# A change to a kernel

A Trainium2 kernel in raw Bass. Each change is traced through the code before it is run; then its result is given, and at the end why.

## The inputs

From the reference program:

~~~python
kernel_name = 'mk_perceiver_d1_seqx_r2_4ba89f'
~~~

The reference program's inputs, by name, type and shape:

~~~text
x: float32 [2, 512, 512]
ctx_1024: float32 [2, 8192, 512]
L0_attn_Wq: float32 [512, 512]
L0_attn_Wkv: float32 [512, 128]
L0_attn_Wo: float32 [512, 512]
L0_attn_norm_w: float32 [512]
L0_attn_norm_b: float32 [512]
L0_attn_out_norm_w: float32 [512]
L0_attn_out_norm_b: float32 [512]
L0_ffn_router_w: float32 [8, 512]
L0_ffn_w_gate: float32 [8, 1024, 512]
L0_ffn_w_up: float32 [8, 1024, 512]
L0_ffn_w_down: float32 [8, 512, 1024]
~~~

## The kernel

This version passes the check below. Parts that the changes do not touch are left out, as marked.

~~~python
from contextlib import ExitStack
import concourse.bass as bass
from concourse import mybir
F32 = mybir.dt.float32
F32R = mybir.dt.float32r
ALU = mybir.AluOpType
ACT = mybir.ActivationFunctionType
AX_X = mybir.AxisListType.X
P = 128
EPS = 1e-5
JITTER = 2.0 * 0.01
LOWEST = -3.0e38
def build(nc, x, ctxN_in, ctxT_in, Wq, Wkv, Wo, norm_w, norm_b, out_norm_w, out_norm_b, routerT, gate_upT, downT, out):
    B, S, D = x.shape
    L = ctxN_in.shape[1]
    E, NF = gate_upT.shape[:2]
    DH = Wkv.shape[1] // 2
    HEADS = Wq.shape[1] // DH
    SCALE = float(DH) ** -0.5
    KD = D // P
    NT = B * S // P
    TB = NT // B
    NC = L // P
    T = B * S
    PAIRS = HEADS // 2
    UNITS = HEADS * TB
    assert B == 2 and D == 512 and S == 512 and DH == 64 and KD == TB and NC % 4 == 0 and NF == 8
# ... lines 28 to 32 left out
    with ExitStack() as top:
        def sem(name):
            return top.enter_context(nc.semaphore(name))
        def sb(scope, name, shape, dt=F32):
            return scope.enter_context(nc.sbuf_tensor(name, shape, dt))
        def split_sb(scope, name, shape):
            return sb(scope, name + "_hi", shape, F32R), sb(scope, name + "_lo", shape, F32R)
        bank = [top.enter_context(nc.psum_tensor(f"bank{i}", [P, 512], F32)) for i in range(8)]
# ... lines 41 to 48 stand in the diff
        x_res = sb(top, "x_res", [P, NT, D])
        xT_hi, xT_lo = split_sb(top, "xT", [P, KD, T])
        xn = sb(top, "xn", [P, TB, D])
        ident = sb(top, "ident", [P, P])
# ... lines 53 to 56 left out
        NORMS = ("a", "b", "b2", "c", "y")
# ... lines 58 to 60 left out
        rstd = {n: sb(top, f"rstd_{n}", [P, NT]) for n in NORMS}
# ... lines 62 to 79 left out
        y_sb = wo_raw
# ... lines 81 to 83 left out
        wq_hi, wq_lo = split_sb(w1, "wq", [P, KD, D])
        wkv_hi, wkv_lo = split_sb(w1, "wkv", [P, KD, 2 * DH])
# ... lines 86 to 91 left out
        nb_row = sb(ab, "nb_row", [P, D])
        ow_row = sb(ab, "ow_row", [P, D])
        ob_row = sb(ab, "ob_row", [P, D])
# ... lines 95 to 105 left out
        q_o = sb(b_, "q_o", [P, PAIRS, 2, S], F32R)
        kT_hi, kT_lo = split_sb(b_, "kT", [P, S])
        vT = activated[:, 0, :]
        vp_hi, vp_lo = split_sb(b_, "vp", [P, TB, 3, DH])
        neg_max = sb(b_, "neg_max", [P, B * UNITS])
        row_sum = sb(b_, "row_sum", [P, B * UNITS])
        row_inv = sb(b_, "row_inv", [P, B * UNITS])
# ... lines 113 to 115 left out
        dnT_hi, dnT_lo = split_sb(c_, "dnT", [P, NF, D])
        hT_hi, hT_lo = split_sb(c_, "hT", [P, NF, T])
# ... lines 118 to 121 left out
        w_loaded, small_loaded = sem("w_loaded"), sem("small_loaded")
        norm_stat = {n: sem(f"norm_{n}_stat") for n in NORMS}
        norm_var = {n: sem(f"norm_{n}_var") for n in NORMS}
# ... lines 125 to 131 stand in the diff
        xT_lo_done = {n: sem(f"xT_{n}_lo") for n in "abc"}
        ctxT_loaded = [sem("ctxT_loaded0"), sem("ctxT_loaded1")]
        ctxN_loaded = [sem("ctxN_loaded0"), sem("ctxN_loaded1")]
        ctxT_hi_done, ctxT_lo_done = sem("ctxT_hi_done"), sem("ctxT_lo_done")
        ctxN_hi_done, ctxN_lo_done = sem("ctxN_hi_done"), sem("ctxN_lo_done")
        x1_done, gelu_done, hid_done = sem("x1_done"), sem("gelu_done"), sem("hid_done")
        hidT_hi_done, hidT_lo_done = sem("hidT_hi_done"), sem("hidT_lo_done")
# ... lines 139 to 145 stand in the diff
        pv_done, oT_hi_done, oT_lo_done = sem("pv_done"), sem("oT_hi_done"), sem("oT_lo_done")
        y_begun, y_done, y_copied, self_added = sem("y_begun"), sem("y_done"), sem("y_copied"), sem("self_added")
        gu_loaded = [sem("gu_loaded0"), sem("gu_loaded1")]
# ... lines 149 to 158 left out
        def f32(ap):
            return ap.bitcast(F32)
        def quarters(b):
# ... lines 162 to 192 stand in the diff
        block = top.enter_context(nc.Block())
        @block.sync
        def _(sp):
# ... lines 196 to 198 left out
            for t in range(TB):
                sp.dma_start(x_res[:, t, :], x_dram[:, t, :]).then_inc(x_loaded[t], 16)
            load_ctx(0, 0)
            sp.dma_start(x_res[:, TB:NT, :], x_dram[:, TB:NT, :]).then_inc(x_rest_loaded, 16)
# ... lines 203 to 206 left out
            for row, w in ((nw_row, norm_w), (nb_row, norm_b), (ow_row, out_norm_w), (ob_row, out_norm_b)):
                sp.dma_start(row[:], w.rearrange("(a d) -> a d", a=1).broadcast_to([P, D])).then_inc(small_loaded, 16)
            sp.dma_start(rw_raw[:], routerT.rearrange("(c p) e -> p c e", p=P)).then_inc(small_loaded, 16)
# ... lines 210 to 220 left out
            def load_down(e, k, first=False):
                if not first:
                    sp.wait_ge(dnT_lo_done, NF * e + 2 * k - 2)
                sp.dma_start(down_raw[:, 2 * (k % 2):2 * (k % 2) + 2, :],
                             downT_pairs[bass.ds(NF // 2 * e + k, 1)].rearrange("a p c d -> p (a c) d")).then_inc(down_loaded[k % 2], 16)
            sp.wait_ge(proj_done, USES * B)
# ... lines 227 to 239 left out
            for t in range(NT):
                sp.wait_ge(combined, NT * (E - 1) + t + 1)
                sp.dma_start(out_dram[:, t, :], x_res[:, t, :]).then_inc(stored, 16)
            sp.wait_ge(stored, 16 * NT)
        @block.gpsimd
        def _(pool):
            nc.gpsimd.memset(ident[:], 0.0).then_inc(const_ready, 1)
# ... lines 247 to 252 left out
            def power(n, g):
                pool.wait_ge(norm_var[n], g + 1)
                tiles = slice(group(n, g).start, group(n, g).stop)
                nc.gpsimd.tensor_tensor(rstd[n][:, tiles], var_eps[n][:, tiles], neg_half[:, 0:len(group(n, g))],
                                        ALU.pow).then_inc(norm_rstd[n], 1)
            def ctx_lo(g, k):
                pool.wait_ge(ctxN_hi_done, g + 1)
                nc.gpsimd.tensor_tensor(ctxN_lo[:, k % 2, :], ctxN_raw[:, (k // 2) % 2, k % 2, :],
                                        f32(ctxN_hi[:, k % 2, :]), ALU.subtract).then_inc(ctxN_lo_done, 1)
            def weight_lo(k):
# ... lines 263 to 265 left out
                nc.gpsimd.tensor_tensor(lo[:, c, :], raw[:, c, :], f32(hi[:, c, :]), ALU.subtract).then_inc(w_lo_done, 1)
                if k == 2 * KD - 1:
                    pool.wait_ge(w_hi_done, 2 * KD + 1)
                    nc.gpsimd.tensor_tensor(wkv_lo[:], wkv_raw[:], f32(wkv_hi[:]), ALU.subtract).then_inc(w_lo_done, 1)
# ... lines 270 to 274 left out
            with pool.Fori(1, NC // 4) as i:
                for k in range(4):
                    ctx_lo(4 * i + k, k)
            for k in range(9):
                ctx_lo(NC + k, k)
                if k == 2:
                    power("b", 0)
                if k == 4:
# ... lines 283 to 290 stand in the diff
            for w in (vp_hi, vp_lo):
# ... lines 292 to 313 stand in the diff
                    pool.wait_ge(inv_done, v + 1)
# ... lines 315 to 328 stand in the diff
        def _(act):
            def xT_hi_tile(n, t, banks):
                act.wait_ge(xn_turned[n], t + 1)
                nc.scalar.activation(xT_hi[:, :, tile_cols(t)], quarters(banks[t % len(banks)]), ACT.Copy).then_inc(xT_hi_done[n], 1)
            for t in range(TB):
                xT_hi_tile("a", t, bank)
            def ctxT_hi_step(g, k, landed, first=False):
# ... lines 336 to 338 left out
                nc.scalar.activation(ctxT_hi[:, k % 2], ctxT_raw[:, (k // 2) % 2, :, tile_cols(k % 2)],
                                     ACT.Copy).then_inc(ctxT_hi_done, 1)
            def gelu_step(g, k, first=False):
                act.wait_ge(x1_done, g + 1)
                if not first:
                    act.wait_ge(hid_done, g - 1)
                nc.scalar.activation(activated[:, k % 2, :], X1[k % 2][:, :], ACT.Gelu_apprx_tanh).then_inc(gelu_done, 1)
            def hid_hi_step(g, k, first=False):
                act.wait_ge(hid_done, g + 1)
                if not first:
                    act.wait_ge(cross_done, g - 1)
                nc.scalar.activation(hidT_hi[:, k % 2, :], hid[:, k % 2, :], ACT.Copy).then_inc(hidT_hi_done, 1)
            def weight_hi(k):
# ... lines 352 to 355 left out
                nc.scalar.activation(hi[:, c, :], raw[:, c, :], ACT.Copy).then_inc(w_hi_done, 1)
                if k == 2 * KD - 1:
                    nc.scalar.activation(wkv_hi[:], wkv_raw[:], ACT.Copy).then_inc(w_hi_done, 1)
# ... lines 359 to 368 left out
            for b in range(B):
                g0 = b * NC
                for k in range(HEAD_STEPS):
                    for t in CTX_TURN[b].get(k, ()):
# ... lines 373 to 376 left out
                with act.Fori(HEAD_STEPS // 4, NC // 4 - 1) as i:
                    for k in range(4):
                        cross_step(4 * i + (g0 + k), k, 16 * i + landed_at(g0 + k + 2))
                for k in range(NC - 4, NC):
                    last = b == B - 1
                    cross_step(g0 + k, k, landed_at(g0 + k + 2), ahead2=not last or k < NC - 2, ahead1=not last or k < NC - 1)
            def guT_hi_step(m, slot, landed, free=None):
                act.wait_ge(gu_loaded[slot], landed)
                if free is not None:
                    act.wait_ge(up_done, free)
# ... lines 387 to 411 stand in the diff
                    act.wait_ge(y_done, TB * b + t + 1)
                    if b == 1:
                        act.wait_ge(self_added, t + 1)
                    nc.scalar.activation(y_sb[:, t, :], Y_OF[b][t][:, :], ACT.Copy).then_inc(y_copied, 1)
            def normalised(n, i, tile, done):
                act.wait_ge(norm_shift[n], 1)
# ... lines 418 to 430 stand in the diff
                        w, i, h = v - SPLIT_LAG, (u - SPLIT_LAG) % TB, (u - SPLIT_LAG) // TB
                        act.wait_ge(prob_turned, w + 1)
                        if HEADS * b + h >= 2:
                            act.wait_ge(pv_done, HEADS * b + h - 1)
                        nc.scalar.activation(probT_hi[:, h % 2, :, tile_cols(i)], quarters(TURN[w % 2]),
                                             ACT.Copy).then_inc(probT_hi_done, 1)
# ... lines 437 to 442 left out
                    t = tile_at(u, (B2_SHIFT_AT, Y_SHIFT_AT)[b] + 1, 1)
                    if t is not None and b == 0:
# ... lines 445 to 451 stand in the diff
                        xT_hi_tile("bc"[b], (TB, 0)[b] + t, NORM_BANKS)
                    p = pair_out(u)
                    if p is not None:
                        act.wait_ge(pv_done, HEADS * b + 2 * p + 2)
                        nc.scalar.activation(q_o[:, p, 0, :], HEAD_OUT[p % 2][:, :], ACT.Copy).then_inc(oT_hi_done, 1)
# ... lines 457 to 460 left out
                    if b == 1 and u == UNITS:
                        nc.scalar.activation(rw[:, :, 0, :], rw_raw[:], ACT.Copy).then_inc(rw_hi_done, 1)
                        for m in range(2):
                            guT_hi_step(m, m, 16)
            def dnT_hi_step(e, c, landed, first):
# ... lines 466 to 468 left out
                nc.scalar.activation(dnT_hi[:, c, :], down_raw[:, c % 4, :], ACT.Copy).then_inc(dnT_hi_done, 1)
# ... lines 470 to 474 left out
            def hT_hi_step(c, s, n, v):
                act.wait_ge(act_done, v + 1)
                nc.scalar.activation(hT_hi[:, c, s * S:(s + 1) * S], hid[:, n % 2, :], ACT.Copy).then_inc(hT_hi_done, 1)
            def expert(e, first, last):
                for n, (c, s) in enumerate(hidden_order(first)):
                    v = 2 * NF * e + n
                    k = n - NF if first else n // 2
# ... lines 482 to 494 stand in the diff
                        nc.scalar.activation(r_exp[:], r_gap[:], ACT.Exp, scale=-1.0).then_inc(route_exp, 1)
            y_copy(1)
# ... lines 497 to 501 left out
        def _(dve):
# ... lines 503 to 505 left out
            def stat_end(n, g):
                tiles = group(n, g)
                dve.wait_ge(norm_stat[n], tiles.start + tiles.stop)
                for t in tiles:
                    V.bn_aggr(mv[n][:, t, :], stats[n][:, t, :]).then_inc(norm_stat[n], 1)
                dve.wait_ge(norm_stat[n], 2 * tiles.stop)
                tiles = slice(tiles.start, tiles.stop)
                V.tensor_scalar_add(var_eps[n][:, tiles], mv[n][:, tiles, 1], EPS).then_inc(norm_var[n], 1)
            def shift_tiles(n, g):
                dve.wait_ge(norm_rstd[n], g + 1)
                tiles = slice(group(n, g).start, group(n, g).stop)
                V.scalar_tensor_tensor(shift[n][:, tiles], mv[n][:, tiles, 0], -1.0, rstd[n][:, tiles],
                                       ALU.mult, ALU.mult).then_inc(norm_shift[n], 1)
            def norm_tile(n, t, done):
                V.tensor_scalar(xn[:, t % TB, :], x_res[:, t, :], mv[n][:, t, 0:1], rstd[n][:, t:t + 1],
                                ALU.subtract, ALU.mult).then_inc(done, 1)
            def xT_lo_tile(n, t, banks):
                dve.wait_ge(xT_hi_done[n], t + 1)
                V.tensor_tensor(xT_lo[:, :, tile_cols(t)], quarters(banks[t % len(banks)]), f32(xT_hi[:, :, tile_cols(t)]),
                                ALU.subtract).then_inc(xT_lo_done[n], 1)
            def b_first(b, t):
                norm_tile("b", TB * b + t, b_plain)
            def b_second_stat(b, t):
                dve.wait_ge(b_plain, TB * b + t + 1)
                stat_tile("b2", xn[:, t, :], TB * b + t)
            def b_scale(t):
                V.scalar_tensor_tensor(xn[:, t, :], xn[:, t, :], mv["b2"][:, t, 0:1], nw_row[:],
                                       ALU.subtract, ALU.mult).then_inc(b_scaled, 1)
            def b_last(t):
                dve.wait_ge(b_scaled, t + 1)
                V.scalar_tensor_tensor(xn[:, t, :], xn[:, t, :], rstd["b2"][:, t:t + 1], nb_row[:],
                                       ALU.mult, ALU.add).then_inc(xn_ready["b"], 1)
# ... lines 538 to 548 left out
            def ctxT_lo_step(g, k):
                dve.wait_ge(ctxT_hi_done, g + 1)
                V.tensor_tensor(ctxT_lo[:, k % 2], ctxT_raw[:, (k // 2) % 2, :, tile_cols(k % 2)], f32(ctxT_hi[:, k % 2]),
                                ALU.subtract).then_inc(ctxT_lo_done, 1)
# ... lines 553 to 557 left out
            def hid_step(g, k, first=False):
# ... lines 559 to 561 left out
                V.tensor_tensor(hid[:, k % 2, :], X1[k % 2][:, :], activated[:, k % 2, :], ALU.mult).then_inc(hid_done, 1)
            def hid_lo_step(g, k):
                dve.wait_ge(hidT_hi_done, g + 1)
                V.tensor_tensor(hidT_lo[:, k % 2, :], hid[:, k % 2, :], f32(hidT_hi[:, k % 2, :]),
                                ALU.subtract).then_inc(hidT_lo_done, 1)
# ... lines 567 to 579 left out
            def b_norm_part(k):
                tiles = range(TB)
                if k == 1:
                    for t in tiles:
                        dve.wait_ge(cross_added, t + 1)
# ... lines 585 to 594 left out
                elif k == 4:
                    dve.wait_ge(small_loaded, 16 * 5)
# ... lines 597 to 614 left out
            for b in range(B):
                g0 = b * NC
                if b == 1:
                    dve.wait_ge(cross_done, NC)
                    for t in range(TB):
                        xt = x_res[:, t, :]
                        V.tensor_tensor(xt, ACC[t][:, :], xt, ALU.add).then_inc(cross_added, 1)
                for k in range(HEAD_STEPS):
                    for t in CTX_TURN[b].get(k, ()):
# ... lines 624 to 626 left out
                with dve.Fori(HEAD_STEPS // 4, NC // 4 - 1) as i:
                    for k in range(4):
                        cross_step(4 * i + (g0 + k), k, 16 * i + landed_at(g0 + k + 1))
                for k in range(NC - 4, NC):
                    last = b == B - 1
                    cross_step(g0 + k, k, landed_at(g0 + k + 1), ahead2=not last or k < NC - 2, ahead1=not last or k < NC - 1)
            def guT_lo_step(m, slot):
                dve.wait_ge(guT_hi_done, m + 1)
                V.tensor_tensor(guT_lo[:, slot], gu_raw[:, slot], f32(guT_hi[:, slot]), ALU.subtract).then_inc(guT_lo_done, 1)
# ... lines 636 to 654 stand in the diff
                    if t == 0:
                        dve.wait_ge(cross_done, B * NC)
                    xt = x_res[:, TB + ADD_ORDER[t], :]
                    V.tensor_tensor(xt, ACC[ADD_ORDER[t]][:, :], xt, ALU.add).then_inc(cross_added, 1)
                t = tile_at(u, B_STAT_AT, 1)
                if t is not None:
                    dve.wait_ge(cross_added, TB + t + 1)
                    stat_tile("b", x_res[:, TB + ADD_ORDER[t], :], TB + ADD_ORDER[t])
                if u == B_STAT_AT + TB:
                    stat_end("b", 1)
                t = tile_at(u, B_FIRST_AT, 1)
                if t is not None:
# ... lines 667 to 670 left out
                t = tile_at(u, B2_STAT_AT, 1)
                if t is not None:
                    b_second_stat(1, t)
                if u == B2_STAT_AT + TB:
# ... lines 675 to 680 stand in the diff
                    dve.wait_ge(y_copied, t + 1)
                    stat_tile("y", y_sb[:, t, :], t)
                if u == Y_STAT_AT + TB:
# ... lines 684 to 694 stand in the diff
                    if t == 0:
                        dve.wait_ge(norm_rstd["c"], 1)
                        dve.wait_ge(xn_turned["b"], NT)
                    norm_tile("c", t, xn_ready["c"])
# ... lines 699 to 705 stand in the diff
                        dve.wait_ge(sim_done, v + 1)
                        V.tensor_reduce(neg_max[:, v:v + 1], SIM[u % 3][:, :], AX_X, ALU.max, negate=True).then_inc(max_done, 1)
# ... lines 708 to 710 left out
                    if 0 <= u - SPLIT_LAG < UNITS:
                        w, i, h = v - SPLIT_LAG, (u - SPLIT_LAG) % TB, (u - SPLIT_LAG) // TB
# ... lines 713 to 721 stand in the diff
                    p = pair_out(u - 1)
                    if p is not None:
                        dve.wait_ge(oT_hi_done, PAIRS * b + p + 1)
                        V.tensor_tensor(q_o[:, p, 1, :], HEAD_OUT[p % 2][:, :], f32(q_o[:, p, 0, :]),
                                        ALU.subtract).then_inc(oT_lo_done, 1)
                    if b == 0 and u == UNITS:
                        k_lo(1)
                    if b == 1 and u == UNITS:
                        dve.wait_ge(rw_hi_done, 1)
                        V.tensor_tensor(rw[:, :, 1, :], rw_raw[:], f32(rw[:, :, 0, :]), ALU.subtract).then_inc(rw_lo_done, 1)
                        for m in range(2):
                            guT_lo_step(m, m)
# ... lines 734 to 737 left out
            def route_parts():
                step = [0]
                def then(ins):
                    step[0] += 1
                    ins.then_inc(route_step, 1)
                    dve.wait_ge(route_step, step[0])
# ... lines 744 to 778 left out
            def hidden_step(c, s, n, v, first):
# ... lines 780 to 783 left out
                V.tensor_tensor(hid[:, n % 2, :], UP[n % 2][:, :], activated[:, n % 2, :], ALU.mult).then_inc(act_done, 1)
                dve.wait_ge(hT_hi_done, v + 1)
                V.tensor_tensor(hT_lo[:, c, s * S:(s + 1) * S], hid[:, n % 2, :],
                                f32(hT_hi[:, c, s * S:(s + 1) * S]), ALU.subtract).then_inc(hT_lo_done, 1)
            def last_norm_part(n):
                tiles = range(TB, NT)
                if n == 0:
                    for t in tiles:
                        dve.wait_ge(y_copied, t + 1)
                        stat_tile("y", y_sb[:, t % TB, :], t)
                    stat_end("y", 1)
                elif n == 1:
                    for t in tiles:
                        V.scalar_tensor_tensor(y_sb[:, t % TB, :], y_sb[:, t % TB, :], mv["y"][:, t, 0:1], ow_row[:],
                                               ALU.subtract, ALU.mult).then_inc(y_scaled, 1)
                elif n == 2:
# ... lines 800 to 818 stand in the diff
                        norm_tile("c", t, xn_ready["c"])
            def expert(e, first, last):
                for n, (c, s) in enumerate(hidden_order(first)):
                    v = 2 * NF * e + n
                    k = n - NF if first else n // 2
                    if first and n == NORM_TURN:
                        for t in range(TB, NT):
                            xT_lo_tile("c", t, Y_OF[1])
                    if first and n == LOGITS_AT:
# ... lines 828 to 840 stand in the diff
                    elif n % 2 == 1 and not (last and k + 2 >= NF):
                        guT_lo_step(NF * e + (NF + k + 2), k % 2)
# ... lines 843 to 846 left out
                for t in range(NT):
                    dve.wait_ge(down_done, NT * e + (t + 1))
                    xt = x_res[:, t, :]
                    V.scalar_tensor_tensor(xt, DOWN_OUT[t % 2][:, :], expert_w[:, t:t + 1], xt,
                                           ALU.mult, ALU.add).then_inc(combined, 1)
# ... lines 852 to 856 left out
        def _(pe):
            def product(out_ap, pairs, start=True, stop=True):
                n = len(pairs)
                for i, ((l_hi, l_lo), (r_hi, r_lo)) in enumerate(pairs):
                    nc.tensor.matmul(out_ap, l_lo, r_hi, start=start and i == 0, stop=False)
                    nc.tensor.matmul(out_ap, l_hi, r_lo, start=False, stop=False)
                    last = nc.tensor.matmul(out_ap, l_hi, r_hi, start=False, stop=stop and i == n - 1)
                return last
            def turn(dst, src):
                for i in range(4):
                    last = nc.tensor.transpose(dst[:, tile_cols(i)], src[:, tile_cols(i)], ident[:])
                return last
            def xn_turn(n, t, banks):
                pe.wait_ge(xn_ready[n], t + 1)
                if t >= len(banks):
                    pe.wait_ge(xT_lo_done[n], t - len(banks) + 1)
                turn(banks[t % len(banks)], xn[:, t % TB, :]).then_inc(xn_turned[n], 1)
            def xT_cols(c, lo, n):
                return xT_hi[:, c, lo:lo + n], xT_lo[:, c, lo:lo + n]
# ... lines 876 to 879 left out
            def x1_step(b, g, k, first=False):
                pe.wait_ge(ctxT_lo_done, g + 1)
                if not first:
                    pe.wait_ge(hid_done, g - 1)
                product(X1[k % 2][:, :],
                        [((ctxT_hi[:, k % 2, c, :], ctxT_lo[:, k % 2, c, :]), xT_cols(c, b * S, S))
                         for c in range(KD)]).then_inc(x1_done, 1)
            def cross_out(g, k, start, stop):
                pe.wait_ge(hidT_lo_done, g + 1)
                pe.wait_ge(ctxN_lo_done, g + 1)
                for t in range(TB):
                    last = product(ACC[t][:, :],
                                   [((hidT_hi[:, k % 2, tile_cols(t)], hidT_lo[:, k % 2, tile_cols(t)]),
                                     (ctxN_hi[:, k % 2, :], ctxN_lo[:, k % 2, :]))], start=start, stop=stop)
# ... lines 894 to 913 stand in the diff
                    x1_step(b, g + 1, k + 1, first)
                if b == 1 and start:
                    pe.wait_ge(cross_added, TB)
                cross_out(g, k, start, stop)
            x1_step(0, 0, 0, first=True)
            for b in range(B):
                g0 = b * NC
                for k in range(HEAD_STEPS):
                    for t in CTX_TURN[b].get(k, ()):
                        xn_turn("ab"[b], t, TURN)
                    cross_step(b, g0 + k, k, start=(k == 0), first=(b == 0 and k == 0))
                with pe.Fori(HEAD_STEPS // 4, NC // 4 - 1) as i:
                    for k in range(4):
                        cross_step(b, 4 * i + (g0 + k), k)
                for k in range(NC - 4, NC - 1):
                    cross_step(b, g0 + k, k)
                if b == 0:
                    pe.wait_ge(xT_lo_done["a"], NT)
                    cross_step(1, g0 + NC - 1, NC - 1, stop=True)
# ... lines 933 to 941 stand in the diff
                    last = product(Y_OF[b][t][:, :],
                                   [((q_o[:, p, 0, tile_cols(t)], q_o[:, p, 1, tile_cols(t)]), (wo_hi[:, p, :], wo_lo[:, p, :]))
                                    for p in range(PAIRS - 1)], stop=False)
                last.then_inc(y_begun, 1)
            def y_end(b):
                pe.wait_ge(oT_lo_done, PAIRS * (b + 1))
                p = PAIRS - 1
                for t in range(TB):
                    product(Y_OF[b][t][:, :],
                            [((q_o[:, p, 0, tile_cols(t)], q_o[:, p, 1, tile_cols(t)]), (wo_hi[:, p, :], wo_lo[:, p, :]))],
                            start=False).then_inc(y_done, 1)
            pe.wait_ge(pads_zero, 4)
            for b in range(B):
                for u in range(PIPE):
                    v = UNITS * b + u
# ... lines 957 to 969 stand in the diff
                        nc.tensor.matmul(SIM[u % 3][:, :], q, kT_lo[:], start=True, stop=False)
                        nc.tensor.matmul(SIM[u % 3][:, :], q, kT_hi[:], start=False, stop=True).then_inc(sim_done, 1)
                    if u >= OUT_LAG:
                        h, j = (u - OUT_LAG) // TB, (u - OUT_LAG) % TB
                        if j == 0:
                            pe.wait_ge(probT_lo_done, TB * (HEADS * b + h + 1))
                            n = PAIRS * b + h // 2
# ... lines 977 to 979 left out
                        last = product(HEAD_OUT[(h // 2) % 2][:, :],
                                       [((vp_hi[:, j, pad].rearrange("p a d -> p (a d)"),
                                          vp_lo[:, j, pad].rearrange("p a d -> p (a d)")),
                                         (probT_hi[:, h % 2, j, :], probT_lo[:, h % 2, j, :]))],
                                       start=h % 2 == 0 and j == 0, stop=h % 2 == 1 and j == TB - 1)
                        if j == TB - 1:
                            last.then_inc(pv_done, 1)
                    if 0 <= u - TURN_LAG < UNITS:
                        w = v - TURN_LAG
                        pe.wait_ge(prob_done, w + 1)
# ... lines 990 to 1001 stand in the diff
                    if b == 0 and u == UNITS + 3:
                        v_turn(1)
                if b == 0:
                    q_pair(1, 0)
                else:
# ... lines 1007 to 1014 stand in the diff
                    pe.wait_ge(act_done, v - 1)
                for kind, bank_of, done in ((0, GATE, gate_done), (1, UP, up_done)):
                    product(bank_of[n % 2][:, :],
                            [((guT_hi[:, slot, kind, j, :], guT_lo[:, slot, kind, j, :]), xT_cols(j, s * S, S))
                             for j in range(KD)]).then_inc(done, 1)
            def expert(e, first, last):
                for n, (c, s) in enumerate(hidden_order(first)):
                    if first:
                        if n == NORM_TURN:
                            pe.wait_ge(y_copied, NT)
                            for t in range(TB, NT):
                                xn_turn("c", t, Y_OF[1])
                        if n == LOGITS_AT:
                            pe.wait_ge(xT_lo_done["c"], NT)
                            pe.wait_ge(rw_lo_done, 1)
                            for half in range(2):
                                for j in range(KD):
# ... lines 1032 to 1034 left out
                                    last = nc.tensor.matmul(TURN[half][0:2 * E, :], both, x_hi, start=False, stop=(j == KD - 1))
                                last.then_inc(logits_done, 1)
                        if n == LOGITS_AT + 1:
                            pe.wait_ge(logits_copied, 2)
                            for t in range(NT):
                                last = nc.tensor.transpose(TURN[0][:, 2 * E * t:2 * E * (t + 1)], logitT[:, tile_cols(t)],
                                                           ident[0:2 * E, 0:2 * E])
                            last.then_inc(logits_turned, 1)
                        pe.wait_ge(guT_lo_done, n + 1)
                    elif n % 2 == 0:
                        pe.wait_ge(guT_lo_done, NF * e + (NF + c + 1))
                    slot = n % 2 if first else c % 2
                    hidden(e, n, slot, s, first)
                for t in range(NT):
                    if t == 0:
                        pe.wait_ge(dnT_lo_done, NF * e + NF)
                        pe.wait_ge(hT_lo_done, 2 * (NF * e + NF) - 1)
                    if t == TB:
                        pe.wait_ge(hT_lo_done, 2 * (NF * e + NF))
                    if not (first and t < 2):
                        pe.wait_ge(combined, NT * e + (t - 1))
                    product(DOWN_OUT[t % 2][:, :],
                            [((hT_hi[:, c, tile_cols(t)], hT_lo[:, c, tile_cols(t)]), (dnT_hi[:, c, :], dnT_lo[:, c, :]))
                             for c in range(NF)]).then_inc(down_done, 1)
# ... lines 1059 to 1093 left out
~~~

## The check

Each version is built for the chip and then run in the instruction-level simulator with its race detector on. The run must end, and the outputs must be finite and agree with the reference within bounds. A version can fail by a data race, a semaphore race, a deadlock, NaN or inf, wrong values, a read of memory that it has not written, or a refusal by the build. The simulator fills memory that was never written with NaN and refuses most reads of bytes that still belong to an earlier tile.

## Change 1, to the kernel above

~~~diff
--- before.py
+++ after.py
@@ -41,8 +41,8 @@
         TURN = bank[0:2]
         X1, ACC = bank[2:4], bank[4:8]
         SIM, HEAD_OUT = bank[2:4] + bank[6:7], bank[4:6]
-        PROJ_OF = ([bank[0], bank[1], bank[0], bank[7], bank[7], bank[7]],
-                   [bank[7], bank[6], bank[7], bank[6], bank[7], bank[7]])
+        K_BANK, V_BANK = (bank[0], bank[7]), (bank[1], bank[6])
+        Q_BANK = ((bank[2], bank[4], bank[5], bank[7]), (bank[7], bank[4], bank[5], bank[7]))
         NORM_BANKS = bank[7:8]
         Y_OF = (bank[2:4] + bank[0:2], bank[0:2] + bank[6:8])
         GATE, UP, DOWN_OUT = bank[2:4], bank[4:6], bank[6:8]
@@ -125,7 +125,7 @@
         norm_rstd = {n: sem(f"norm_{n}_rstd") for n in NORMS}
         norm_shift = {n: sem(f"norm_{n}_shift") for n in ("b2", "y")}
         b_plain, b_scaled, b_weighted = sem("norm_b_plain"), sem("norm_b_scaled"), sem("norm_b_weighted")
-        y_scaled, y_weighted, y_normed = sem("norm_y_scaled"), sem("norm_y_weighted"), sem("norm_y_done")
+        y_scaled, y_weighted, x_biased = sem("norm_y_scaled"), sem("norm_y_weighted"), sem("x_biased")
         xn_ready = {n: sem(f"xn_{n}_ready") for n in "abc"}
         xn_turned = {n: sem(f"xn_{n}_turned") for n in "abc"}
         xT_hi_done = {n: sem(f"xT_{n}_hi") for n in "abc"}
@@ -139,7 +139,7 @@
         cross_done, cross_added = sem("cross_done"), sem("cross_added")
         w_hi_done, w_lo_done, pads_zero = sem("w_hi_done"), sem("w_lo_done"), sem("pads_zero")
         proj_done, proj_hi_done, proj_lo_done = sem("proj_done"), sem("proj_hi_done"), sem("proj_lo_done")
-        vT_done = sem("vT_done")
+        vT_done, v_turned, v_hi_done, v_lo_done = sem("vT_done"), sem("v_turned"), sem("v_hi_done"), sem("v_lo_done")
         sim_done, max_done, exp_done = sem("sim_done"), sem("max_done"), sem("exp_done")
         inv_done, prob_done = sem("inv_done"), sem("prob_done")
         prob_turned, probT_hi_done, probT_lo_done = sem("prob_turned"), sem("probT_hi_done"), sem("probT_lo_done")
@@ -162,31 +162,34 @@
             return b[:, :].rearrange("p (c q) -> p c q", c=4)
         def tile_cols(t):
             return slice(t * P, (t + 1) * P)
-        USES = 2 + PAIRS
-        LOS = 2 + 1 + 2 * PAIRS
+        USES = 1 + PAIRS
+        LOS = 2 + 2 * PAIRS
+        def split_to(p):
+            return 2 + 2 * (p + 1)
         TURN_LAG, SPLIT_LAG = 5, 4
         OUT_LAG = SPLIT_LAG + TB + 2
         PIPE = UNITS + OUT_LAG
         def pair_out(u):
             w = u - OUT_LAG + 1
             return w // (2 * TB) if w >= 0 and w % (2 * TB) == 2 * TB - 1 else None
-        ADD_AT, B_STAT_AT, B_FIRST_AT, B2_STAT_AT, B2_SHIFT_AT = 0, 1, 8, 9, 16
-        Y_STAT_AT, Y_SHIFT_AT, C_STAT_AT, C_NORM_AT = 0, 7, 12, 25
-        TURN_AT = (21, 27)
-        Q_AT = ({1: 4, 2: 10, 3: 16}, {2: 3, 3: 8})
+        ADD_AT, B_STAT_AT, B_FIRST_AT, B2_STAT_AT, B2_SHIFT_AT, B_BIAS_AT = 0, 1, 7, 8, 15, 19
+        Y_STAT_AT, Y_SHIFT_AT, Y_ADD_AT, C_STAT_AT, C_NORM_AT = 4, 11, 15, 16, 26
+        X_BIAS_AT = 22
+        TURN_AT = (22, 29)
+        Q_AT = {1: 2, 2: 4, 3: 10}
         def tile_at(u, first, every):
             t = (u - first) // every
             return t if u >= first and (u - first) % every == 0 and t < TB else None
-        ADD_ORDER = (2, 3, 0, 1)
-        def q_at(b, u):
-            return [p for p in Q_AT[b] if Q_AT[b][p] == u]
+        ADD_ORDER = (2, 0, 1, 3)
+        def q_at(u):
+            return [p for p in Q_AT if Q_AT[p] == u]
         def group(n, g):
             if n == "a":
                 return (range(0, TB // 2), range(TB // 2, TB), range(TB, NT))[g]
             return range(TB * g, TB * g + TB)
         def hidden_order(e_first):
             return [(c, s) for s in range(2) for c in range(NF)] if e_first else [(c, s) for c in range(NF) for s in range(2)]
-        NORM_TURN, LOGITS_AT, ROUTE_AT = NF - 1, NF, NF + 1
+        NORM_TURN, LOGITS_AT, ROUTE_AT = NF - 2, NF, NF + 1
         CTX_TURN = ({5: (TB, TB + 1), 6: (TB + 2, TB + 3)}, {6: (0, 1), 7: (2, 3)})
         def landed_at(g):
             return 16 * (g // 4 + 1)
@@ -283,8 +286,14 @@
                     power("b2", 0)
                 if k >= 1:
                     weight_lo(k - 1)
+            def x_bias(t):
+                pool.wait_ge(b_plain, t + 1)
+                nc.gpsimd.tensor_tensor(x_res[:, t, :], x_res[:, t, :], ob_row[:], ALU.add).then_inc(x_biased, 1)
+            pool.wait_ge(small_loaded, 16 * 5)
             for k in range(9, 12):
                 ctx_lo(NC + k, k)
+                x_bias(k - 9)
+            x_bias(TB - 1)
             with pool.Fori(NC // 4 + 3, B * NC // 4) as i:
                 for k in range(4):
                     ctx_lo(4 * i + k, k)
@@ -292,22 +301,11 @@
                 for side in (0, 2):
                     nc.gpsimd.memset(f32(w[:, :, side, :]), 0.0).then_inc(pads_zero, 1)
             def b_weight(t):
-                if t == 0:
-                    pool.wait_ge(small_loaded, 16 * 5)
                 pool.wait_ge(b_scaled, TB + t + 1)
                 nc.gpsimd.tensor_tensor(xn[:, t, :], xn[:, t, :], nw_row[:], ALU.mult).then_inc(b_weighted, 1)
-            def b_bias(t):
-                pool.wait_ge(b_weighted, t + 1)
-                nc.gpsimd.tensor_tensor(xn[:, t, :], xn[:, t, :], nb_row[:], ALU.add).then_inc(xn_ready["b"], 1)
             def y_weight(t):
                 pool.wait_ge(y_scaled, t + 1)
                 nc.gpsimd.tensor_tensor(y_sb[:, t, :], y_sb[:, t, :], ow_row[:], ALU.mult).then_inc(y_weighted, 1)
-            def y_bias(t):
-                pool.wait_ge(y_weighted, t + 1)
-                nc.gpsimd.tensor_tensor(y_sb[:, t, :], y_sb[:, t, :], ob_row[:], ALU.add).then_inc(y_normed, 1)
-            def y_add(t):
-                pool.wait_ge(y_normed, t + 1)
-                nc.gpsimd.tensor_tensor(x_res[:, t, :], x_res[:, t, :], y_sb[:, t, :], ALU.add).then_inc(self_added, 1)
             for b in range(B):
                 for u in range(UNITS):
                     v = UNITS * b + u
@@ -315,14 +313,15 @@
                     p = prob[:, v % SLOTS, :]
                     nc.gpsimd.tensor_tensor(p, p, row_inv[:, v:v + 1].broadcast_to([P, S]), ALU.mult).then_inc(prob_done, 1)
                     for n, at in ((("b", B_STAT_AT + TB), ("b2", B2_STAT_AT + TB)),
-                                  (("y", Y_STAT_AT + TB), ("c", C_STAT_AT + 3 * TB - 2)))[b]:
+                                  (("y", Y_STAT_AT + TB), ("c", C_STAT_AT + 2 * TB - 1)))[b]:
                         if u == at:
                             power(n, 1 - b)
-                    for step, first, every in (((b_weight, B2_SHIFT_AT + 1, 2), (b_bias, B2_SHIFT_AT + 2, 2)),
-                                               ((y_weight, Y_SHIFT_AT + 1, 3), (y_bias, Y_SHIFT_AT + 2, 3), (y_add, Y_SHIFT_AT + 3, 3)))[b]:
-                        t = tile_at(u, first, every)
-                        if t is not None:
-                            step(t)
+                    t = tile_at(u, (B2_SHIFT_AT, Y_SHIFT_AT)[b] + 1, 2)
+                    if t is not None:
+                        (b_weight, y_weight)[b](t)
+                    t = tile_at(u, X_BIAS_AT, 2)
+                    if t is not None and b == 1:
+                        x_bias(TB + t)
             power("y", 1)
             power("c", 1)
         @block.scalar
@@ -387,25 +386,25 @@
                 nc.scalar.activation(guT_hi[:, slot], gu_raw[:, slot], ACT.Copy).then_inc(guT_hi_done, 1)
             def k_hi(b):
                 act.wait_ge(proj_done, USES * b + 1)
-                ps = PROJ_OF[b][0]
+                ps = K_BANK[b]
                 nc.scalar.activation(vT[DH:P, :], ps[DH:P, :], ACT.Copy).then_inc(vT_done, 1)
                 for half in (slice(0, DH), slice(DH, P)):
                     nc.scalar.activation(kT_hi[half, :], ps[0:DH, :], ACT.Copy).then_inc(proj_hi_done, 1)
             def v_hi(b):
-                act.wait_ge(proj_done, USES * b + 2)
+                act.wait_ge(v_turned, b + 1)
                 if b == 1:
                     act.wait_ge(pv_done, HEADS)
-                nc.scalar.activation(vp_hi[:, :, 1, :], PROJ_OF[b][1][:, 0:TB * DH].rearrange("p (t d) -> p t d", t=TB),
-                                     ACT.Copy).then_inc(proj_hi_done, 1)
+                nc.scalar.activation(vp_hi[:, :, 1, :], V_BANK[b][:, 0:TB * DH].rearrange("p (t d) -> p t d", t=TB),
+                                     ACT.Copy).then_inc(v_hi_done, 1)
             def q_hi(b, p):
-                act.wait_ge(proj_done, USES * b + 3 + p)
+                act.wait_ge(proj_done, USES * b + 2 + p)
                 if b == 1:
                     if p < PAIRS - 1:
                         act.wait_ge(y_begun, 1)
                     else:
                         act.wait_ge(y_done, TB)
                 for r, half in enumerate((slice(0, DH), slice(DH, P))):
-                    nc.scalar.activation(q_o[half, p, r, :], PROJ_OF[b][2 + p][half, :], ACT.Copy,
+                    nc.scalar.activation(q_o[half, p, r, :], Q_BANK[b][p][half, :], ACT.Copy,
                                          scale=SCALE).then_inc(proj_hi_done, 1)
             def y_copy(b):
                 for t in range(TB):
@@ -418,13 +417,12 @@
                 nc.scalar.activation(tile, tile, ACT.Identity, bias=shift[n][:, i:i + 1],
                                      scale=rstd[n][:, i:i + 1]).then_inc(done, 1)
             k_hi(0)
+            q_hi(0, 0)
             v_hi(0)
-            q_hi(0, 0)
             for b in range(B):
                 if b == 1:
                     q_hi(1, 0)
                     y_copy(0)
-                    q_hi(1, 1)
                 for u in range(PIPE):
                     v = UNITS * b + u
                     if 0 <= u - SPLIT_LAG < UNITS:
@@ -445,7 +443,7 @@
                         normalised("b2", TB + t, xn[:, t, :], b_scaled)
                     elif t is not None:
                         normalised("y", t, y_sb[:, t, :], y_scaled)
-                    for p in q_at(b, u):
+                    for p in q_at(u):
                         q_hi(b, p)
                     t = tile_at(u, TURN_AT[b], 2)
                     if t is not None:
@@ -482,13 +480,13 @@
                     if first and n == NORM_TURN:
                         for t in range(TB, NT):
                             xT_hi_tile("c", t, Y_OF[1])
+                    if first:
+                        guT_hi_step(n + 2, n % 2, 16 * (n // 2 + 2), n + 1)
                     if k >= 0 and (first or n % 2 == 0):
                         dnT_hi_step(e, k, 32 * e + 16 * (k // 4 + 1), first)
                     silu_step(n, v, first and n < 2)
                     hT_hi_step(c, s, n, v)
-                    if first:
-                        guT_hi_step(n + 2, n % 2, 16 * (n // 2 + 2), n + 1)
-                    elif n % 2 == 1 and not (last and k + 2 >= NF):
+                    if not first and n % 2 == 1 and not (last and k + 2 >= NF):
                         guT_hi_step(NF * e + NF + k + 2, k % 2, 64 * e + 16 * (NF // 2 + k // 2 + 2), v + 1)
                     if first and n == ROUTE_AT + 3:
                         act.wait_ge(route_gap, 1)
@@ -636,19 +634,19 @@
             def k_lo(b):
                 dve.wait_ge(proj_hi_done, LOS * b + 2)
                 for half in (slice(0, DH), slice(DH, P)):
-                    V.tensor_tensor(kT_lo[half, :], PROJ_OF[b][0][0:DH, :], f32(kT_hi[0:DH, :]), ALU.subtract).then_inc(proj_lo_done, 1)
+                    V.tensor_tensor(kT_lo[half, :], K_BANK[b][0:DH, :], f32(kT_hi[0:DH, :]), ALU.subtract).then_inc(proj_lo_done, 1)
             def v_lo(b):
-                dve.wait_ge(proj_hi_done, LOS * b + 3)
-                V.tensor_tensor(vp_lo[:, :, 1, :], PROJ_OF[b][1][:, 0:TB * DH].rearrange("p (t d) -> p t d", t=TB),
-                                f32(vp_hi[:, :, 1, :]), ALU.subtract).then_inc(proj_lo_done, 1)
+                dve.wait_ge(v_hi_done, b + 1)
+                V.tensor_tensor(vp_lo[:, :, 1, :], V_BANK[b][:, 0:TB * DH].rearrange("p (t d) -> p t d", t=TB),
+                                f32(vp_hi[:, :, 1, :]), ALU.subtract).then_inc(v_lo_done, 1)
             def q_lo(b, p):
-                dve.wait_ge(proj_hi_done, LOS * b + 3 + 2 * p + 2)
+                dve.wait_ge(proj_hi_done, LOS * b + split_to(p))
                 for r, (own, other) in enumerate(((slice(0, DH), slice(DH, P)), (slice(DH, P), slice(0, DH)))):
-                    V.scalar_tensor_tensor(q_o[other, p, r, :], PROJ_OF[b][2 + p][own, :], SCALE, f32(q_o[own, p, r, :]),
+                    V.scalar_tensor_tensor(q_o[other, p, r, :], Q_BANK[b][p][own, :], SCALE, f32(q_o[own, p, r, :]),
                                            ALU.mult, ALU.subtract).then_inc(proj_lo_done, 1)
             k_lo(0)
+            q_lo(0, 0)
             v_lo(0)
-            q_lo(0, 0)
             def b_behind(u):
                 t = tile_at(u, ADD_AT, 1)
                 if t is not None:
@@ -675,6 +673,10 @@
                     stat_end("b2", 1)
                 if u == B2_SHIFT_AT:
                     shift_tiles("b2", 1)
+                t = tile_at(u, B_BIAS_AT, 2)
+                if t is not None:
+                    dve.wait_ge(b_weighted, t + 1)
+                    V.tensor_tensor(xn[:, t, :], xn[:, t, :], nb_row[:], ALU.add).then_inc(xn_ready["b"], 1)
             def c_behind(u):
                 t = tile_at(u, Y_STAT_AT, 1)
                 if t is not None:
@@ -684,11 +686,16 @@
                     stat_end("y", 0)
                 if u == Y_SHIFT_AT:
                     shift_tiles("y", 0)
-                t = tile_at(u, C_STAT_AT, 3)
+                t = tile_at(u, Y_ADD_AT, 2)
+                if t is not None:
+                    dve.wait_ge(y_weighted, t + 1)
+                    dve.wait_ge(x_biased, t + 1)
+                    V.tensor_tensor(x_res[:, t, :], x_res[:, t, :], y_sb[:, t, :], ALU.add).then_inc(self_added, 1)
+                t = tile_at(u, C_STAT_AT, 2)
                 if t is not None:
                     dve.wait_ge(self_added, t + 1)
                     stat_tile("c", x_res[:, t, :], t)
-                if u == C_STAT_AT + 3 * TB - 2:
+                if u == C_STAT_AT + 2 * TB - 1:
                     stat_end("c", 0)
                 t = tile_at(u, C_NORM_AT, 2)
                 if t is not None:
@@ -699,7 +706,6 @@
             for b in range(B):
                 if b == 1:
                     q_lo(1, 0)
-                    q_lo(1, 1)
                 for u in range(PIPE):
                     v = UNITS * b + u
                     if u < UNITS:
@@ -713,9 +719,9 @@
                         dve.wait_ge(probT_hi_done, w + 1)
                         V.tensor_tensor(probT_lo[:, h % 2, :, tile_cols(i)], quarters(TURN[w % 2]),
                                         f32(probT_hi[:, h % 2, :, tile_cols(i)]), ALU.subtract).then_inc(probT_lo_done, 1)
-                    for p in q_at(b, u):
+                    (b_behind, c_behind)[b](u)
+                    for p in q_at(u):
                         q_lo(b, p)
-                    (b_behind, c_behind)[b](u)
                     t = tile_at(u, TURN_AT[b] + 1, 2)
                     if t is not None:
                         xT_lo_tile("bc"[b], (TB, 0)[b] + t, NORM_BANKS)
@@ -800,19 +806,15 @@
                     dve.wait_ge(norm_rstd["y"], 2)
                     for t in tiles:
                         dve.wait_ge(y_scaled, t + 1)
-                        V.scalar_tensor_tensor(y_sb[:, t % TB, :], y_sb[:, t % TB, :], rstd["y"][:, t:t + 1], ob_row[:],
-                                               ALU.mult, ALU.add).then_inc(y_normed, 1)
+                        dve.wait_ge(x_biased, t + 1)
+                        V.scalar_tensor_tensor(x_res[:, t, :], y_sb[:, t % TB, :], rstd["y"][:, t:t + 1], x_res[:, t, :],
+                                               ALU.mult, ALU.add).then_inc(self_added, 1)
                 elif n == 3:
-                    for t in tiles:
-                        dve.wait_ge(y_normed, t + 1)
-                        xt = x_res[:, t, :]
-                        V.tensor_tensor(xt, xt, y_sb[:, t % TB, :], ALU.add).then_inc(self_added, 1)
-                elif n == 4:
                     for t in tiles:
                         dve.wait_ge(self_added, t + 1)
                         stat_tile("c", x_res[:, t, :], t)
                     stat_end("c", 1)
-                elif n == 5:
+                elif n == 4:
                     dve.wait_ge(norm_rstd["c"], 2)
                     dve.wait_ge(xn_turned["c"], TB)
                     for t in tiles:
@@ -828,13 +830,14 @@
                         for half in range(2):
                             dve.wait_ge(logits_done, half + 1)
                             V.tensor_copy(logitT[:, half * S:(half + 1) * S], TURN[half][0:2 * E, :]).then_inc(logits_copied, 1)
+                    if first:
+                        guT_lo_step(n + 2, n % 2)
                     if k >= 0 and (first or n % 2 == 0):
                         dve.wait_ge(dnT_hi_done, NF * e + k + 1)
                         V.tensor_tensor(dnT_lo[:, k, :], down_raw[:, k % 4, :], f32(dnT_hi[:, k, :]),
                                         ALU.subtract).then_inc(dnT_lo_done, 1)
                     hidden_step(c, s, n, v, first and n < 2)
                     if first:
-                        guT_lo_step(n + 2, n % 2)
                         last_norm_part(n)
                         if ROUTE_AT <= n < ROUTE_AT + 5:
                             next(route)
@@ -894,20 +897,23 @@
                 last.then_inc(cross_done, 1)
             def k_and_v(b):
                 pe.wait_ge(xT_lo_done["b"], TB * (b + 1))
-                product(PROJ_OF[b][0][:, :], [((wkv_hi[:, c, :], wkv_lo[:, c, :]), xT_cols(c, b * S, S))
+                product(K_BANK[b][:, :], [((wkv_hi[:, c, :], wkv_lo[:, c, :]), xT_cols(c, b * S, S))
                                               for c in range(KD)]).then_inc(proj_done, 1)
             def v_turn(b):
                 pe.wait_ge(vT_done, b + 1)
                 for t in range(TB):
-                    last = nc.tensor.transpose(PROJ_OF[b][1][:, t * DH:(t + 1) * DH], vT[DH:P, tile_cols(t)], ident[DH:P, DH:P])
-                last.then_inc(proj_done, 1)
+                    last = nc.tensor.transpose(V_BANK[b][:, t * DH:(t + 1) * DH], vT[DH:P, tile_cols(t)], ident[DH:P, DH:P])
+                last.then_inc(v_turned, 1)
             def q_pair(b, p):
-                before = {(0, 0): 2, (1, 0): 2, (1, 1): 3, (1, 2): 5}.get((b, p), 3 + 2 * p)
-                if (b, p) == (0, 1):
-                    pe.wait_ge(cross_added, NT)
-                else:
-                    pe.wait_ge(proj_lo_done, LOS * b + before)
-                product(PROJ_OF[b][2 + p][:, :], [((wq_hi[:, c, tile_cols(p)], wq_lo[:, c, tile_cols(p)]), xT_cols(c, b * S, S))
+                if b == 0 and p == 0:
+                    pe.wait_ge(hid_done, B * NC - 1)
+                elif b == 0:
+                    pe.wait_ge(cross_added, TB + 1 + p)
+                elif p == 0:
+                    pe.wait_ge(proj_lo_done, LOS + split_to(-1))
+                elif p == PAIRS - 1:
+                    pe.wait_ge(proj_lo_done, LOS + split_to(0))
+                product(Q_BANK[b][p][:, :], [((wq_hi[:, c, tile_cols(p)], wq_lo[:, c, tile_cols(p)]), xT_cols(c, b * S, S))
                                                   for c in range(KD)]).then_inc(proj_done, 1)
             def cross_step(b, g, k, ahead1=True, start=False, stop=False, first=False):
                 if ahead1:
@@ -933,9 +939,9 @@
                 else:
                     pe.wait_ge(w_lo_done, 2 * KD + 1)
                     k_and_v(0)
-                    v_turn(0)
                     q_pair(0, 0)
                     cross_step(b, g0 + NC - 1, NC - 1, ahead1=False, stop=True)
+                    v_turn(0)
             def y_begin(b):
                 pe.wait_ge(oT_lo_done, PAIRS * (b + 1) - 1)
                 for t in range(TB):
@@ -957,13 +963,12 @@
                     if u < UNITS:
                         h, i = u // TB, u % TB
                         if u % (2 * TB) == 0:
-                            pe.wait_ge(proj_lo_done, LOS * b + 3 + h + 2)
-                        if b == 1 and u == 0:
-                            pe.wait_ge(y_copied, TB)
-                        if (b, u) == (0, 2):
+                            pe.wait_ge(proj_lo_done, LOS * b + split_to(h // 2))
+                        if b == 1 and u < 3:
+                            pe.wait_ge(y_copied, (1, 2, TB)[u])
+                        if u == 2:
                             pe.wait_ge(cross_added, TB + 1)
-                        if (b, u) == (1, 2):
-                            pe.wait_ge(proj_lo_done, LOS * b + 3 + 4)
+                            pe.wait_ge(v_lo_done, b + 1)
                         if u >= 3:
                             pe.wait_ge(exp_done, v - 2)
                         q = q_o[:, h // 2, h % 2, tile_cols(i)]
@@ -990,12 +995,12 @@
                         if w >= 2:
                             pe.wait_ge(probT_lo_done, w - 1)
                         turn(TURN[w % 2], prob[:, w % SLOTS, :]).then_inc(prob_turned, 1)
-                    t = tile_at(u - 1, TURN_AT[b], 2)
+                    t = tile_at(u, TURN_AT[b], 2)
                     if t is not None:
                         if t == 0:
                             pe.wait_ge(proj_lo_done, LOS * (b + 1))
                         xn_turn("bc"[b], (TB, 0)[b] + t, NORM_BANKS)
-                    for p in q_at(b, u - 1):
+                    for p in q_at(u):
                         q_pair(b, p)
                     if b == 0 and u == UNITS - 1:
                         k_and_v(1)
@@ -1007,8 +1012,6 @@
                     pe.wait_ge(xT_lo_done["c"], TB)
                 y_begin(b)
                 y_end(b)
-                if b == 0:
-                    q_pair(1, 1)
             def hidden(e, n, slot, s, first):
                 v = 2 * NF * e + n
                 if not (first and n < 2):
~~~

### Trace

1. Hunks in order.
- Banks: PROJ_OF becomes K_BANK (0,7), V_BANK (1,6), Q_BANK (2,4,5,7 / 7,4,5,7).
- Semaphores: y_normed goes; x_biased, v_turned, v_hi_done, v_lo_done arrive.
- Constants: USES, LOS, split_to, unit timings, ADD_ORDER (2,0,1,3), NORM_TURN 6.
- Pool: x_bias adds ob_row into x_res; b_bias, y_bias, y_add leave.
- ACT: k/v/q splits on new banks and counts, q before v, guT_hi_step earlier.
- DVE: the same for lows; xn bias and x_res add arrive; last_norm_part shrinks to n=4; guT_lo_step earlier.
- PE: v_turn after the last cross_step, new q_pair waits, new waits at u<3.

2. Counts, with PAIRS=4, TB=4, UNITS=32, OUT_LAG=10, PIPE=42. proj_done per b: k 1, q 4, so 5 = USES. PE order is k, q0, then q1..q3 at u=2,4,10, and `USES * b + 2 + p` names each. proj_hi_done and proj_lo_done per b: 2 + 8 = 10 = LOS, and split_to(p) gives 4,6,8,10. k(1) comes at u=31, after q(0,3) at u=10, so the order holds. SP's `USES * B` = 10 still means every read of wq and wkv is over.

3. First banks of b=0. k into bank 0: `pe.wait_ge(xT_lo_done["b"], TB * (b + 1))` frees the TURN banks. q(0,0) into bank 2 = X1[0]: last user is even step B*NC-2, and hid_done B*NC-1 is exactly its reader. cross_step between q and v_turn accumulates in banks 4 to 7 only. v_turn into bank 1 waits vT_done. Does k_hi overwrite vT = activated slot 0 too soon? proj_done 1 follows cross_out(B*NC-2) on PE, which waited hidT_lo_done B*NC-1, so hid has read it.

4. Order k, q, v on three engines. PE: k, q0, last cross, v_turn. ACT: k_hi, q_hi, v_hi. DVE: k_lo, q_lo, v_lo. The last cross needs hid_lo of the last step, which DVE issued before k_lo. No cycle.

5. Reuse in b=0. SIM[0] = bank 2 at u=0 waits proj_lo_done 4, covering q_lo(0,0). SIM[2] = bank 6 at u=2 waits cross_added 5, and ADD_ORDER[0]=2 is bank 6. q(0,1) bank 4 waits 6 (tile 0), q(0,2) bank 5 waits 7 (tile 1), q(0,3) bank 7 waits 8 (tile 3). These adds are at DVE u=1,2,3. Turn w=0 in bank 0 needs prob, hence k_lo; w=1 in bank 1 at u=6 follows the v_lo_done wait at u=2.

6. Do the HEAD_OUT banks hold q still? Bank 4 is first written at u=10; PE at u=8 waits split_to(1)=6. Bank 5 is first written at u=18; u=16 waits 8. Bank 7 for xn_turn waits `LOS * (b + 1)`. All three readers are finished.

7. b=1. q(1,0) in bank 7 waits 12, k_lo(1). q(1,1) and q(1,2) have no wait: banks 4 and 5 were last read by oT_lo, and y_end(0) waited oT_lo_done 4 earlier on PE. q(1,3) waits 14, q_lo(1,0). q_hi's overwrite of q_o waits y_begun, or y_done TB for the last pair. The Y tiles in banks 2,3,0,1 are released by y_copied 1, 2, TB at u=0,1,2; turns in 0,1 begin at u=5. Bank 6 at u=2 waits v_lo_done 2. The v_hi(1) and v_lo(1) calls are in omitted lines; the old wait `LOS * b + 3 + h + 2` at u=0 counted v's low, so the call stands before b=1's units need it.

8. Transposes at 22,24,26,28. PE u=24 waits xT_lo of t=0 at DVE u=23, which first splits w=19, turned on PE at u=24 ahead of xn_turn. No cycle. xn_ready["b"] 5 comes from DVE u=19, after b_weight at Pool u=16. k_and_v(1) at u=31 needs DVE u=29. For b=1, norms at 26..32 feed turns at 29..35 and lows at 30..36, inside PIPE.

9. Pool against DVE. Pool at u first waits inv_done v+1. The inverse's unit on DVE is left out. Gaps: y 8 to 11, b2 12 to 15, c 23 to 26, add 12 to 15, bias 16 to 19, all three units. "b" goes from stat_end at 5 to first at 7, a gap of two where it was three. An inverse issued one or two units late is in time, since that part precedes b_behind in the unit; three would close a cycle. The printed lines do not show three.

10. x_bias. For t=0..3, b_plain t+1 says norm_tile has read x_res. ob_row was loaded under `pool.wait_ge(small_loaded, 16 * 5)`, five DMAs (four rows and rw_raw), which also covers b_weight's nw_row. b_plain in cross half 1 comes from DVE's early steps, before Pool's power("b2", 0) is possible. For t=4..7, b_plain was met in b=0. Readers: DVE's add waits y_weighted and x_biased; last_norm n=2 waits x_biased t+1. The sum x + ob + y*ow equals the former one. Operands are SBUF, legal on GpSimd.

11. self_added now rises on DVE only: 4 in units 15..21, 4 in n=2. c stats at 16..22 wait t+1; y_copy(1)'s overwrite of y_sb waits it too. n=3 feeds Pool's power("c",1), n=4 waits norm_rstd 2 and writes xn after xn_turned TB. PE's NORM_TURN at n=6 waits xn_ready and y_copied NT; DVE and ACT read the turned banks at the head of their own n=6. No loop back to DVE n=4.

12. Experts. guT_hi(n+2) waits up_done n+1, the products of step n, which need only act_done of step n-2. DVE's low follows ahead of hidden_step. Could SP hold gu(n+2) behind a load_down that waits dnT_lo? At n=9, ACT wants gu(11) before dnT(1), and load_down(0,2) waits dnT_lo_done 2. SP's interleaving is left out; gu(11)'s slot is free from step 7, so only a down load placed two steps early would hang.

13. Weighing. No printed line yields a fault. The riskiest new access is the score in bank 2 over q(0,0), closed by `pe.wait_ge(proj_lo_done, LOS * b + split_to(h // 2))`. Residual risk is a hang from the two-unit gap for "b" or from SP's load order. The forecast is a pass.

Verdict before the run: it passes the check (chance of passing: 84 in 100).

### Result

The version passed the check.

## Why change 1 passed

A near version deadlocked:

~~~text
DeadlockException: Deadlock detected!
simulate(): machine quiescent with 65 timeline(s) still parked — deadlock:
  core 0 I-101: parked on SemWait { wait: SyncWait { sync_type: semaphore, id: 161, ant_name: Some("proj_done"), wait_mode: sem_ge_imm, wait_value: Some(10), wait_reg: None }, receive_overhead_ns: 0 }
  core 0 I-2406: parked on SemWait { wait: SyncWait { sync_type: semaphore, id: 162, ant_name: Some("proj_hi_done"), wait_mode: sem_ge_imm, wait_value: Some(6), wait_reg: None }, receive_overhead_ns: 7 }
[cut]
~~~

From that version to this one:

~~~diff
--- before.py
+++ after.py
@@ -177,5 +177,5 @@
         X_BIAS_AT = 22
         TURN_AT = (22, 29)
-        Q_AT = {1: 1, 2: 3, 3: 10}
+        Q_AT = {1: 2, 2: 4, 3: 10}
         def tile_at(u, first, every):
             t = (u - first) // every
@@ -720,7 +720,7 @@
                         V.tensor_tensor(probT_lo[:, h % 2, :, tile_cols(i)], quarters(TURN[w % 2]),
                                         f32(probT_hi[:, h % 2, :, tile_cols(i)]), ALU.subtract).then_inc(probT_lo_done, 1)
+                    (b_behind, c_behind)[b](u)
                     for p in q_at(u):
                         q_lo(b, p)
-                    (b_behind, c_behind)[b](u)
                     t = tile_at(u, TURN_AT[b] + 1, 2)
                     if t is not None:
~~~

The place most likely to break is the first q pair inside the b=0 unit loop. `q_pair(0, 1)` waits `cross_added` `TB + 1 + p` = 6, because bank 4 holds ACC[0] until its add, the second in ADD_ORDER, which DVE issues in b_behind(1).

In the near version `Q_AT` puts pair 1 at u=1, and DVE runs `q_lo(b, p)` before `(b_behind, c_behind)[b](u)`. So DVE waits `proj_hi_done` split_to(1) = 6. That needs q_hi(0,1), which needs the product, which needs `cross_added` 6, which stands behind DVE's own wait. The message's `proj_hi_done` 6 is that wait. `proj_done` 10 matches SP's wait `sp.wait_ge(proj_done, USES * B)`, a bystander.

Here pair 1 sits at u=2, one unit after its add, and b_behind also precedes q_lo. Either edit alone appears enough to break this cycle (not run). Pairs 2 and 3 need 7 and 8, issued at u=2 and u=3, before u=4 and u=10.

The rule comes from the code: an engine's stream stops at its wait, so any increment by that same engine that the wait depends on must stand ahead of it. The message confirms the stop.

On a chip. No chip run of this version is shown, and a pass in the simulator leaves that open.

The trace in hindsight. Step 5 decided it: waits 6, 7 and 8 against adds "at DVE u=1,2,3", with the pairs at u=2,4,10 from step 2; both recount correctly. It did not set q_lo's place in the DVE unit against b_behind, which is the order that the near version broke. Step 12's "need only act_done of step n-2" is too strong: PE also waits `guT_lo_done` `n + 1` and, at n=6, 8 and 9, on the turns and the logits; these come from earlier steps, so its conclusion stands. Steps 7 (the v(1) calls), 9 (the unit in which the inverse is issued), 10 (the early b_first calls) and 12 (SP's interleaving) rested on left-out lines. The pass settles that the two-unit gap for "b" and the load order do not hang in the simulator.

To carry over. When work is moved between numbered units of a software pipeline, check on each engine that the increment a chain needs is issued before that engine's own wait on the chain's result, down to the order of calls within one unit.
